# A change to a kernel

A Trainium2 kernel in Tile for eight cores. Each change is traced through the code before it is run; then its result is given, and at the end why.

## The inputs

From the reference program:

~~~python
kernel_name = 'mk_flamingo_gated_d1_seqx_r4_8085e8'
~~~

The reference program's inputs, by name, type and shape, before any split over the cores:

~~~text
x: bfloat16 [32, 100, 512]
ctx_1024: bfloat16 [32, 361, 256]
g_xattn: bfloat16 [1]
g_ffn: bfloat16 [1]
L0_xattn_Wq: bfloat16 [512, 2048]
L0_xattn_Wk: bfloat16 [256, 2048]
L0_xattn_Wv: bfloat16 [256, 2048]
L0_xattn_Wo: bfloat16 [2048, 512]
L0_xattn_gq: bfloat16 [128]
L0_xattn_gk: bfloat16 [128]
L0_ffn_w_gate: bfloat16 [2048, 512]
L0_ffn_w_up: bfloat16 [2048, 512]
L0_ffn_w_down: bfloat16 [512, 2048]
~~~

## The kernel

This version passes the check below.

~~~python
import math
import concourse.bass as bass
import concourse.tile as tile
from concourse import mybir
from concourse.masks import make_identity
F32 = mybir.dt.float32
BF16 = mybir.dt.bfloat16
ACT = mybir.ActivationFunctionType
ALU = mybir.AluOpType
AX = mybir.AxisListType
ALL = ("core_a", "core_b", "hbm")
GROUPS = [list(range(8))]
MAGIC = 12582912.0
SHIFT, BOUND = 50.0, 120.0
NB, S, SKV, DIM, CD, H, D, FF = 4, 100, 361, 512, 256, 16, 128, 2048
CH = [(0, 128), (128, 128), (256, 105)]
NBUF = {"k": 2, "s": 2, "a": 2, "m": 1, "w": 1}
ORDER = """
l0 l0 fw l0 c0 c0:v k0.3 k0.3:a k0.3:g k0.2 k0.2:a l0 l0 gn l0:v k0.1 k0.1:v k0.1:g k0.0 gn gn gn k0.0:a q0 q0:a
k0.2:a k1.2 k1.2:v th k1.1 k1.1:v q0:a th k1.0 j0 j0 k1.0:a j0 k1.3 q1 n0.1 th k1.1:v gn gn k1.3:v j0 j0 th q1:a q1:a
k2.0 th k2.0:v n0.2 k0.0:g n0.0 n0.3 k1.3:v i0 i0 k1.0:g k2.0:g k2.2 k2.2:v s0.2 j1 j1 q2 n1.1 n1.0 s0.0 q2:v k1.2:v
k2.1 j1 s0.2 j1 s0.0 k2.3 n1.3 n1.2 k2.1:a l1 l2 k2.1:v k2.2:g s0.1 k3.0 k2.3:a l1 i1 l1 k3.0:a k2.3:g s0.1 n2.2 s0.3
s0.3 d0:g k3.1 k3.1:a k3.1:g d0:g k3.2 n2.1 n2.3 n2.0 q3 j1 l1 q2:v l1 j2 c1 k3.3 l3 q3:a j2 i2 j2 k3.2:a i1 l1:v c1:v
s1.0 j2 k3.3:v s1.0 k4.1 k4.1:a s1.2 q4 s1.2 j2 b0 k3.0:g k4.3 s1.1 n3.1 s1.3 l2 q4:a wa q3:v wa j3 s1.1 k4.3:a k3.3:g
n3.3 k4.2 p0 k3.2:g n3.2 c2 k4.0 n3.0 s1.3 i2 p0:a j3 q4:g i3 k4.3:g k4.1:g wa k4.2:a b0 c2:v wa wa r0 wa r0:v s2.2 j4
p1 k5.3 s2.1 n4.3 o0 n4.1 wa k4.2:g k4.0:a s2.2 j3 p1:v k5.3:v o0 r1 r1:v wb d1:v k4.0:g d1:g s2.0 k5.1 l2 s2.1 k5.0
j3 l2 j3 wb wb q5 s2.3 k5.1:a s2.0 k5.0:a j4 q5:a k6.0 q6 b1 n4.0 i3 s2.3 k6.0:a l3 j4 q6:a s3.0 n4.2 i4 k5.2 wo0.0
k5.1:g n5.1 s3.2 k5.2:a s3.0 k5.0:g k5.3:g j4 n5.3 k6.1 s3.1 k6.3 n5.0 b1 j4 i4 s3.2 k6.1:a s3.1 d2:g k5.2:g d2:g q5:a
o1 l2 p2 p2:a o1 k6.3:a l2:a q6:g s3.3 q7 k6.2 q7:a s3.3 r2 s4.1 wc0 wc1 wc0 wc2 wc1 wc2 k7.0 r2:a k6.2:a k7.0:a s4.1
n5.2 k6.1:g k6.2:g d3:v b2 s4.0 j5 wo0.1 d3:g i5 s4.0 k7.1 q7:g k6.0:g k7.0:g k6.3:g j5 k7.1:a k7.1:g b2 wc3 r3 wc0
s4.3 k7.2 wc0:a j5 r3:a i5 s4.3 k8.0 j6 s4.2 o2 s4.2 k7.2:v p3 o2 k7.3 j5 wc1 j6 p3:a wc2 wc1:a wc2:a k7.3:a k8.0:v j5
q8 b3 wc4 wc3 q8:a b3 c3 n6.2 c3:a n6.1 n6.3 s5.2 s5.2 wo0.2 s5.0 k8.1 n6.0 wc3 s5.0 l3 o3 s5.1 j6 i6 k8.0:a s5.1 r4
k7.3:a r4:a wc3:v q8:g k8.2 s5.3 o3 wc5 wc4 k8.1:v wc5 k7.2:g d4:g d4:g p4 wc4 n7.0 j7 j6 k8.3 n7.1 n7.2 i6 s5.3 p4:a
k8.3:a k8.2:a wc4:v j6 n7.3 wc5 wc5:v wd fp r5 r5:a s6.0 b4 s6.2 wo0.3 k9.1 s6.0 j7 j7 i7 k9.1:a wt0:a i7 s6.2 d5:g q9
j8 k9.0 k9.0:a k9.3 s6.1 n8.0 s6.1 k9.3:a b4 k8.2:g k8.3:g k9.0:g k8.1:g q9:v l3 j7 j7 o4 s6.3 k9.2 s6.3 o4 n8.2 p5
d5:v n8.3 s7.2 b5 k9.2:v s7.0 k10.0 j8 s7.2 p5:v b5 wo1.0 n8.1 s7.3 q9:g d6:g k9.1:g s7.0 k10.0:a k9.3:a k10.1 k10.1:a
i8 d6:g q10 s7.3 wt0 j9 n9.1 p6 k9.2:v q10:a n9.2 ln0 ln0 s7.1 i8 j8 j8 p6:a s7.1 k10.3 k10.3:a d7:g q11 j8 r6 l3 s8.1
q10:g ln0 ln0 ln0 ln0 ln0 ln0 ln0 ln0 j9 q11:a r6:a l3:a o5 o5 b6 s8.1 n9.0 k10.2 s8.3 k11.2 k10.2:a ln0 k11.2:a s8.3
s8.0 n9.3 i9 k10.1:g r7 k11.0 wo1.1 k12.0 s8.2 k11.0:a r7:a k12.0:a i9 j9 s8.0 b6 ln0 k10.0:v k10.3:g k10.2:g q11:g
d7:g n10.1 o6 o6 k11.1 j9 j10 k11.3 j9 xq0 s8.2 k11.3:v k11.1:v p7 xq0:a j10 p7:a b7 s9.3 s9.3 n10.0 s9.1 k12.2 n10.3
s9.1 k12.2:a g0.0 s9.0 wo1.2 o7 g0.0 j10 g0.0 g0.0 s9.0 s9.2 n10.2 g0.6 i10 s9.2 k11.2:g d8:v b7 o7 wo1.3 j11 r8
k11.1:v j11 g0.6 j11 g0.6 g0.0 k11.0:v k12.0:a wt1:v g0.0 r8:a g0.6 j10 wt1 ln1 j10 ln1 g0.6 ln1 i10 g0.1 n11.0 g0.1
g0.1 g0.1 g0.1 g0.4 g0.4 g0.6 p8 ln1 g0.4 p8:a ln1 g0.4 q12 q12:a g0.1 g0.1 g0.4 ln1 g0.4 k12.3 d8:g k12.3:a p9 p9:a
b8 s10.3 s10.3 g0.3 g0.3 b8 g0.2 g0.3 g0.2 k13.0 q13 s10.0 n11.1 o8 s10.1 n11.2 k13.0:v g0.3 g0.2 g0.2 q13:a g0.2
s10.0 o8 g0.2 r9 s10.1 q12:g d9:g k11.3:g n11.3 i11 j11 s10.2 r9:a s10.2 k13.2 n12.0 k12.1 k12.1:a ln1 g0.3 d9:g j11
ln1 q13:g k12.3:g ln1 g0.3 g0.3 q14 s11.3 p10 i11 q14:a k13.2:a s11.3 p10:a b9 s11.2 j12 j12 j12 k13.1 k13.1:a g0.5
g0.5 s11.2 d10:g k12.1:g k12.2:g k13.2:g d10:g k13.0:g n12.2 n12.3 o9 k14.0 k13.3 k14.0:a s11.1 s11.0 b9 ln1 o9 j12
k14.1 r10 k13.3:a s11.1 s11.0 k13.1:g d11:g q14:g d11:g j12 g0.6 g0.3 b10 g0.7 s12.2 s12.0 n12.1 r10:a k14.1:a g0.5
b10 i12 g0.7 k13.3:a g0.5 i12 g0.7 g0.5 g0.5 g0.7 g0.7 ln1 k15.1 r11 n13.2 j13 n13.0 n13.1 p11 n13.3 r11:v g0.7 ln1
wo2.0 b11 k14.3 k15.1:a p11:a i13 j13 s12.2 k14.3:a s12.0 wo2.1 k14.2 xq1 k14.2:a xq1:a k15.3 s12.1 o10 s12.1 j13
k15.3:a b11 g1.6 g1.6 g1.6 o11 o10 g0.5 g0.7 o11 g0.7 g0.5 s12.3 wo2.2 j13 wo2.3 k14.2:g k14.1:g k14.3:g k14.0:a g1.6
i13 s12.3 wt2:a j14 g1.6 g0.7 h0 j13 g1.6 h0 g1.6 h0 k15.0 wt2 k15.2 ln2 hb0 x0.0 ln2 hb0 ln2 x0.0 x0.2 k15.0:a j14
k15.2:a g1.1 g1.1 g1.1 g1.1 g1.1 ln2 g1.0 g1.0 j14 g1.2 g1.2 q15 r12 g1.0 g1.2 g1.0 q15:a g1.2 ln2 r12:a x0.1 g1.1 ln2
x0.2 g1.0 x0.3 g1.2 g1.0 ln2 g1.2 ln2 g1.3 g1.3 g1.3 g1.3 g1.3 n14.2 n14.1 n14.3 s13.3 j14 n14.0 s13.3 i14 s13.0 ln2
g1.3 j14 g1.3 x0.3 p12 g1.1 x0.1 ln2 p12:v d12:g q15:g g1.7 s13.0 s13.1 g1.7 s13.1 i14 y0.0 s13.2 g1.4 s13.2 j15
k15.0:g d12:g s14.2 b12 n15.0 y0.1 k15.3:g n15.3 s14.0 y0.2 g1.7 ln2 g1.4 g1.7 s14.2 j15 s14.0 g1.4 j15 b12 ln2 y0.3
yt0:a s14.1 o12 o12 s14.3 j15 s14.1 g1.4 s14.3 g1.5 g1.5 g1.3 g1.7 p13 yt0 g1.4 j15 g1.7 g1.4 ob0 p13:a g1.5 g1.5 g1.5
g1.7 g1.5 k15.2:g d13:g d13:g k15.1:g xq2 r13 r13:a xq2:a n15.1 n15.2 p14 p14:a b13 s15.1 d14:g se0 d14:g g2.7 s15.0
g2.2 r14 i15 g2.7 i15 s15.0 g2.7 r14:a s15.1 b13 g1.5 b14 s15.3 s15.2 s15.3 g2.2 s15.2 g2.2 d15:g d15:g g2.2 g2.7
wo3.0 o13 g1.7 g1.5 b14 o14 g1.7 o13 o14 h1 h1 g2.7 g2.2 g2.7 g2.2 h1 p15 r15 p15:a b15 g2.6 r15:a g2.6 g2.6 o15 hb1
wo3.1 g2.1 b15 wo3.2 g2.6 g2.6 x1.1 o15 wo3.3 x1.2 g2.6 g2.1 g2.1 g2.1 g2.1 x1.1 g2.1 g2.3 g2.3 ln3 ln3 ln3 g2.3 g2.0
g2.0 g2.3 ln3 ln3 ln3 g2.3 ln3 g2.3 ln3 g2.0 g2.0 g2.0 ln3 g2.0 ln3 ln3 ok x1.0 ok x1.0 g2.1 x1.2 ln3 x1.3 x1.3 g2.5
g2.4 g2.4 g2.5 g2.5 g2.5 g2.3 hb1 g2.6 g2.5 g2.5 g2.4 g2.4 g2.4 g2.4 y1.0 y1.1 y1.2 y1.3 yt1:a ok xq3 yt1 ob1 se1
xq3:a g3.0 st g3.0 g2.3 g2.5 g2.7 g2.5 g2.7 g2.7 g3.6 g3.0 g3.6 h2 g3.4 g3.6 h2 h2 hb2 hb2 x2.1 x2.0 x2.1 x2.0 g3.3
g3.2 x2.3 x2.3 x2.2 g3.3 x2.2 g3.4 g3.2 g3.2 g3.4 g3.3 g3.3 g3.6 y2.0 y2.1 y2.2 y2.3 yt2:a g0.1 g3.2 g2.0 g3.4 g3.1
yt2 ob2 se2 g3.1 g3.1 g3.1 g3.3 g3.5 g3.7 g3.5 g3.5 g3.5 g3.5 h3 g3.7 g3.7 g3.7 h3 h3 h3 hb3 x3.0 x3.0 x3.1 x3.1 x3.2
x3.2 x3.3 x3.3 hb3 y3.0256 y3.1256 y3.2256 y3.3256 ob3.256 se3.256 y3.00 g0.4 g3.0 g1.2 g2.1 g0.0 g2.4 g3.1 g0.2 g1.1
ok y3.10 y3.20 g1.0 g2.2 ok g1.4 y3.30 ob3.0 se3.0 ok
"""
def input_shard_spec():
    return {
        "x": (ALL, None, None),
        "ctx_1024": (ALL, None, None),
        "L0_ffn_w_gate": (ALL, None),
        "L0_ffn_w_up": (ALL, None),
        "L0_ffn_w_down": (None, ALL),
    }
def kernel(tc: tile.TileContext, ins: dict, outs: list) -> None:
    nc = tc.nc
    V, A, P, T, SY = nc.vector, nc.scalar, nc.gpsimd, nc.tensor, nc.sync
    x, ctx = ins["x"], ins["ctx_1024"]
    out = outs[0]
    with tc.sbuf_pool(name="pp", bufs=1) as pp, tc.psum_pool(name="psum", bufs=1) as ps:
        wpool = tc.sbuf_pool(name="wp", bufs=1)
        wp = wpool.__enter__()
        def bank(tag, shape, dt=F32):
            return ps.tile(shape, dt, tag=tag, name="ps_" + tag, bufs=NBUF[tag])
        A.preload_act_table_set("natural_log_exp_and_others")
        x_sb = pp.tile([S, NB, DIM], BF16, name="x_sb")
        wo = pp.tile([128, H, DIM], BF16, name="wo")
        gat = pp.tile([128, 8, 3072], BF16, name="gat")
        loc = wp.tile([128, 3072], BF16, name="loc")
        wq = pp.tile([128, 4, H * D], BF16, name="wq")
        wk = pp.tile([128, 2, H * D], BF16, name="wk")
        wv = pp.tile([128, 2, H * D], BF16, name="wv")
        ctxn = pp.tile([128, NB, 3, CD], BF16, name="ctxn")
        ctxTs = {}
        xnT = pp.tile([128, 4, NB, S], BF16, name="xnT")
        g2 = pp.tile([128, 2], BF16, name="g2")
        gs = pp.tile([128, 1], F32, name="gs")
        gg = pp.tile([128, 2], BF16, name="gg")
        tgx = pp.tile([128, 2], F32, name="tgx")
        ws = pp.tile([128, 3], F32, name="ws")
        idq = pp.tile([S, S], F32, name="idq")
        fl = pp.tile([128, 2], F32, name="fl")
        soc = pp.tile([128, 2], F32, name="soc")
        cst = pp.tile([128, 4], F32, name="cst")
        wgn = wp.tile([128, 2, DIM], BF16, name="wgn")
        wun = wp.tile([128, 2, DIM], BF16, name="wun")
        wdn = wp.tile([128, 4, 256], BF16, name="wdn")
        dens = pp.tile([S, NB, 16], BF16, name="dens")
        gsf = pp.tile([128, 1], F32, name="gsf")
        gb = pp.tile([128, 1], F32, name="gb")
        bad = pp.tile([128, 1], F32, name="bad")
        okc = pp.tile([S, 8, 1], F32, name="okc")
        flag = pp.tile([1, 1], mybir.dt.int32, name="flag")
        mcx = pp.tile([S, NB], F32, name="mcx")
        x1 = pp.tile([S, NB, DIM], F32, name="x1")
        identf = pp.tile([128, 128], F32, name="identf")
        identb = pp.tile([128, 128], BF16, name="identb")
        make_identity(nc, identb[:])
        V.tensor_copy(identf[:], identb[:])
        wqv = ins["L0_xattn_Wq"][:, :].rearrange("(c p) n -> p c n", p=128)
        wkv = ins["L0_xattn_Wk"][:, :].rearrange("(c p) n -> p c n", p=128)
        wvv = ins["L0_xattn_Wv"][:, :].rearrange("(c p) n -> p c n", p=128)
        def ld_ctx(b, e):
            e.dma_start(out=ctxn[:, b, 0:2, :], in_=ctx[b, 0:256, :].rearrange("(j p) c -> p j c", p=128))
            e.dma_start(out=ctxn[0:105, b, 2, :], in_=ctx[b, 256:361, :])
        def ld_w(t, v, g):
            SY.dma_start(out=t[:, :, g * 512:(g + 1) * 512], in_=v[:, :, g * 512:(g + 1) * 512])
        ld_ctx(0, SY)
        A.dma_start(out=x_sb[:, 0, :], in_=x[0, :, :])
        ld_w(wk, wkv, 0)
        ld_w(wq, wqv, 0)
        A.dma_start(out=g2[:, 0:1], in_=ins["L0_xattn_gq"][:].rearrange("(p o) -> p o", o=1))
        A.dma_start(out=g2[:, 1:2], in_=ins["L0_xattn_gk"][:].rearrange("(p o) -> p o", o=1))
        ld_w(wk, wkv, 1)
        ld_w(wq, wqv, 1)
        ld_w(wv, wvv, 0)
        ld_w(wk, wkv, 2)
        ld_w(wq, wqv, 2)
        ld_w(wv, wvv, 1)
        SY.dma_start(out=x_sb[:, 1:4, :], in_=x[1:4, :, :].rearrange("b s d -> s b d"))
        ld_w(wk, wkv, 3)
        ld_w(wq, wqv, 3)
        ld_w(wv, wvv, 2)
        ld_ctx(1, SY)
        ld_w(wv, wvv, 3)
        SY.dma_start(out=wgn[:], in_=ins["L0_ffn_w_gate"][:, :].rearrange("(j p) c -> p j c", p=128))
        SY.dma_start(out=wun[:], in_=ins["L0_ffn_w_up"][:, :].rearrange("(j p) c -> p j c", p=128))
        SY.dma_start(out=wdn[:], in_=ins["L0_ffn_w_down"][:, :].rearrange("(j p) c -> p j c", p=128))
        for b in range(2, NB):
            ld_ctx(b, SY)
        A.dma_start(out=gg[:, 0:1], in_=ins["g_xattn"][:].rearrange("(p o) -> p o", p=1).broadcast_to([128, 1]))
        A.dma_start(out=gg[:, 1:2], in_=ins["g_ffn"][:].rearrange("(p o) -> p o", p=1).broadcast_to([128, 1]))
        wov = ins["L0_xattn_Wo"][:, :].rearrange("(h p) n -> p h n", p=128)
        SY.dma_start(out=wo[:, 0:6, :], in_=wov[:, 0:6, :])
        zero = wp.tile([128, 384], BF16, name="zero")
        V.memset(zero[:], 0.0)
        onesb = pp.tile([128, 1], BF16, name="onesb")
        V.memset(onesb[:], 1.0)
        onesf = pp.tile([128, 128], F32, name="onesf")
        V.memset(onesf[:], 1.0 / (FF * DIM))
        V.tensor_scalar(idq[:], identf[:S, :S], 127.0, None, op0=ALU.mult)
        magic = pp.tile([128, 1], F32, name="magic")
        V.memset(magic[:], MAGIC)
        kqs = []
        for i in range(6):
            t = pp.tile([128, 384], BF16, name=f"kq{i}")
            V.memset(t[:, SKV:384], 0.0)
            kqs.append(t)
        def warm(n, cols=384):
            pd = bank("w", [128, 384])
            for _ in range(n):
                T.matmul(pd[:, :cols], zero[:, 0:128], zero[:, :cols], start=True, stop=True)
        pick = [""]
        def cp(dst, src, e, scale=None):
            e = pick[0] or e
            if e == "a":
                A.activation(dst, src, ACT.Copy, scale=1.0 if scale is None else scale)
            elif scale is not None:
                V.tensor_scalar(dst, src, scale, None, op0=ALU.mult)
            else:
                V.tensor_copy(dst, src)
        def sq(dst, src, e):
            e = pick[0] or e
            if e == "a":
                A.activation(dst, src, ACT.Square)
            else:
                (P if e == "g" else V).tensor_tensor(dst, src, src, op=ALU.mult)
        def ln1(b):
            st = pp.tile([S, 6], F32, name="st", bufs=2)
            mv = pp.tile([S, 2], F32, name="mv", bufs=2)
            V.bn_stats(st[:], x_sb[:, b, :])
            V.bn_aggr(mv[:], st[:])
            yield
            rs = pp.tile([S, 1], F32, name="rs", bufs=2)
            A.activation(rs[:], mv[:, 1:2], ACT.Ln, bias=1e-5)
            yield
            A.activation(rs[:], rs[:], ACT.Exp, scale=-0.5)
            yield
            xn = pp.tile([S, DIM], BF16, name="xn", bufs=1)
            V.tensor_scalar(xn[:], x_sb[:, b, :], mv[:, 0:1], rs[:], op0=ALU.subtract, op1=ALU.mult)
            yield
            pt = bank("s", [128, 4, S], BF16)
            for c in range(4):
                T.transpose(pt[:, c, :], xn[:, c * 128:(c + 1) * 128], identb[:S, :S])
            yield
            cp(xnT[:, :, b, :], pt[:], "a")
        def ctx_t(b):
            pt = bank("s", [128, 2, 384], BF16)
            for c in range(2):
                for (o, n) in CH:
                    T.transpose(pt[:, c, o:o + n], ctxn[:n, b, o // 128, c * 128:(c + 1) * 128], identb[:n, :n])
            yield
            ctxTs[b] = pp.tile([128, 2, 384], BF16, name="ctxT", bufs=2)
            cp(ctxTs[b][:, :, 0:SKV], pt[:, :, 0:SKV], "v" if b else "a")
        def bcast(dst, col, n=S):
            T.matmul(dst, col.broadcast_to([n, 128]), identb[:n, :n], start=True, stop=True)
        part = pp.tile([128, 3, 2], F32, name="part")
        parts = pp.tile([128, 8, 6], F32, name="parts")
        thr = pp.tile([128, 6], F32, name="thr")
        def wabs():
            for i, w in enumerate((wgn, wun, wdn)):
                for hf in range(2):
                    jk = wp.tile([128, 512], BF16, name="jk", bufs=1)
                    src = w[:].rearrange("p a b -> p (a b)")[:, hf * 512:(hf + 1) * 512]
                    if hf == 0:
                        A.activation(jk[:], src, ACT.Abs, accum_out=part[:, i, hf:hf + 1])
                    else:
                        V.tensor_reduce(part[:, i, hf:hf + 1], src, axis=AX.X, op=ALU.add, apply_absolute_value=True)
                    yield
            with tc.collective(replica_groups=GROUPS, shared_outs=[parts[:]], sems=1) as cc:
                (recv,) = cc.sems
                inc = cc.remote_dma_broadcast_einops(parts[:], part[:].rearrange("p f h -> p (f h)"), remote_sem=recv, repeat="R p f -> S p R f")
                cc.wait_inc(recv, inc, acquire=[parts[:]])
            P.memset(wo[0:1, 6, 0:1], 0.0)
            SY.dma_start(out=wo[:, 6:16, :], in_=wov[:, 6:16, :])
        def wquant():
            tot = pp.tile([128, 3], F32, name="tot")
            V.tensor_reduce(tot[:], parts[:].rearrange("p r (f h) -> p f r h", h=2), axis=AX.XY, op=ALU.add)
            yield
            pm = bank("w", [128, 3])
            T.matmul(pm[:], onesf[:], tot[:], start=True, stop=True)
            yield
            V.tensor_scalar(ws[:], pm[:], 1e-5, None, op0=ALU.max)
            V.tensor_scalar(thr[:, 0:3], ws[:], 0.5, None, op0=ALU.mult)
            V.tensor_scalar(thr[:, 3:6], ws[:], -0.5, None, op0=ALU.mult)
            V.tensor_scalar(cst[:, 0:1], ws[:, 0:1], 0.15, -1.0, op0=ALU.min, op1=ALU.mult)
            V.scalar_tensor_tensor(bad[:], ws[:, 0:1], 0.15, bad[:], op0=ALU.is_gt, op1=ALU.max)
            V.tensor_tensor(cst[:, 1:2], ws[:, 0:1], ws[:, 1:2], op=ALU.mult)
            V.tensor_scalar(cst[:, 2:3], ws[:, 2:3], 1.0 / 127.0, None, op0=ALU.mult)
            V.tensor_copy(fl[:, 0:1], cst[:, 1:2])
            V.tensor_copy(fl[:, 1:2], ws[:, 1:2])
            V.tensor_scalar(soc[:], fl[:], cst[:, 2:3], tgx[:, 1:2], op0=ALU.mult, op1=ALU.mult)
            V.reciprocal(fl[:], fl[:])
            V.tensor_scalar(fl[:], fl[:], 1e-5, None, op0=ALU.mult)
        def wquant_v(i, half):
            w = (wgn, wun, wdn)[i]
            if i < 2:
                src = w[:, half, :].rearrange("p (d e) -> p d e", d=4)
            else:
                src = w[:, :, half * 128:(half + 1) * 128]
            lo = wp.tile([128, 4, 128], BF16, name="lo", bufs=2)
            V.tensor_scalar(lo[:], src, thr[:, 3 + i:4 + i], None, op0=ALU.is_lt)
            yield
            wt = wp.tile([128, 4, 128], BF16, name="wt", bufs=3)
            V.scalar_tensor_tensor(wt[:], src, thr[:, i:i + 1], lo[:], op0=ALU.is_gt, op1=ALU.subtract)
            yield
            pt = bank("s", [128, 4, 128], BF16)
            for d in range(4):
                T.transpose(pt[:, d, :], wt[:, d, :], identb[:])
            yield
            if i < 2:
                dst = loc[:, i * 1024:(i + 1) * 1024].rearrange("p (d e) -> p d e", d=4)[:, :, half * 128:(half + 1) * 128]
            else:
                dst = loc[:, 2048 + half * 512:2048 + (half + 1) * 512].rearrange("p (d e) -> p d e", d=4)
            cp(dst, pt[:], "av"[half])
        def wgather():
            with tc.collective(replica_groups=GROUPS, shared_outs=[gat[:]], sems=1) as cc:
                (recv,) = cc.sems
                inc = cc.remote_dma_broadcast_einops(gat[:], loc[:], remote_sem=recv, repeat="R p f -> S p R f")
                cc.wait_inc(recv, inc, acquire=[gat[:]])
        U = [{} for _ in range(16)]
        oTs, rbs = {}, {}
        def q_mm(u):
            b, g = u // 4, u % 4
            pq = bank("a", [128, 4, S])
            for hl in range(4):
                h = g * 4 + hl
                for c in range(4):
                    T.matmul(pq[:, hl, :], wq[:, c, h * D:(h + 1) * D], xnT[:, c, b, :], start=c == 0, stop=c == 3)
            yield
            qb = pp.tile([128, 4, S], BF16, name="qb", bufs=3)
            cp(qb[:], pq[:], "a")
            U[u]["qb"] = qb
            yield
            q2 = pp.tile([128, 4, S], BF16, name="q2", bufs=2)
            sq(q2[:], qb[:], "g")
            U[u]["q2"] = q2
        def mbank(u):
            if "m" not in U[u]:
                U[u]["m"] = bank("m", [128, 16])
            return U[u]["m"]
        def k_norm(u):
            rk = pp.tile([128, 12], F32, name="rk", bufs=3)
            A.activation(rk[:], mbank(u)[:, 0:12], ACT.Ln, scale=1.0 / D, bias=1e-5)
            yield
            A.activation(rk[:], rk[:], ACT.Exp, scale=-0.5)
            U[u]["rk"] = rk
        def q_norm(u, gs=gs):
            m = mbank(u)
            for hl in range(4):
                T.matmul(m[:S, 12 + hl:13 + hl], U[u]["q2"][:, hl, :], onesb[:], start=True, stop=True)
            yield
            rf = pp.tile([S, 4], F32, name="rf", bufs=2)
            A.activation(rf[:], m[:S, 12:16], ACT.Ln, scale=1.0 / D, bias=1e-5)
            yield
            rq = pp.tile([S, 4], BF16, name="rq", bufs=2)
            A.activation(rq[:], rf[:], ACT.Exp, scale=-0.5)
            yield
            qb = U[u]["qb"]
            pb = bank("a", [128, 4, S])
            for hl in range(4):
                bcast(pb[:, hl, :], rq[:, hl:hl + 1])
            yield
            qn = pp.tile([128, 4, S], BF16, name="qn", bufs=2)
            V.scalar_tensor_tensor(qn[:], qb[:], gs[:], pb[:], op0=ALU.mult, op1=ALU.mult)
            U[u]["qn"] = qn
        def k_mm(u, hl):
            b, g = u // 4, u % 4
            h = g * 4 + hl
            pk = bank("k", [128, SKV])
            for c in range(2):
                T.matmul(pk[:], wk[:, c, h * D:(h + 1) * D], ctxTs[b][:, c, 0:SKV], start=c == 0, stop=c == 1)
            yield
            kt = pp.tile([128, SKV], BF16, name="kt", bufs=13)
            kq = kqs[(u * 4 + hl) % 6]
            U[u]["kt", hl], U[u]["kq", hl] = kt, kq
            cp(kt[:], pk[:], "va"[hl % 2])
            yield
            sq(kq[:, 0:SKV], kt[:], "g")
        def k_ss(u, hl):
            for j in range(3):
                T.matmul(mbank(u)[:, hl * 3 + j:hl * 3 + j + 1], U[u]["kq", hl][:, j * 128:(j + 1) * 128], onesb[:], start=True, stop=True)
        def probs(u):
            if "pT" not in U[u]:
                U[u]["pT"] = pp.tile([128, 3, 4, S], BF16, name="pT", bufs=2)
            return U[u]["pT"]
        def score(u, hl, safe=False):
            kt, rk, qn = U[u]["kt", hl], U[u]["rk"] if safe else None, U[u]["qn"]
            sc = bank("s", [128, 3, S])
            for j, (o, n) in enumerate(CH):
                T.matmul(sc[:n, j, :], kt[:, o:o + n], qn[:, hl, :], start=True, stop=True)
            if safe:
                pT = probs(u)
                sf = fp.tile([128, 4, S], F32, name="hs", bufs=2)
                pr = bank("w", [S, SKV])
                for j, (o, n) in enumerate(CH):
                    V.tensor_scalar(sf[:n, j, :], sc[:n, j, :], rk[:n, hl * 3 + j:hl * 3 + j + 1], None, op0=ALU.mult)
                    T.transpose(pr[:, o:o + n], sf[:n, j, :], identf[:n, :n])
                top = fp.tile([S, 1], F32, name="top", bufs=2)
                V.tensor_reduce(top[:], pr[:], axis=AX.X, op=ALU.max)
                pb = bank("w", [128, S])
                T.matmul(pb[:], top[:].broadcast_to([S, 128]), identf[:S, :S], start=True, stop=True)
                for j, (o, n) in enumerate(CH):
                    V.tensor_tensor(sf[:n, j, :], sf[:n, j, :], pb[:n, :], op=ALU.subtract)
                    A.activation(pT[:n, j, hl, :], sf[:n, j, :], ACT.Exp)
                return
            yield
            pT, rk = probs(u), U[u]["rk"]
            for j, (o, n) in enumerate(CH):
                A.activation(pT[:n, j, hl, :], sc[:n, j, :], ACT.Exp, scale=rk[:n, hl * 3 + j:hl * 3 + j + 1], bias=-SHIFT)
        def den(u):
            pT = U[u]["pT"]
            sm = pp.tile([128, 4, S], BF16, name="sm", bufs=2)
            U[u]["sm"] = sm
            (V if pick[0] == "v" else P).tensor_tensor(sm[:], pT[:, 0], pT[:, 1], op=ALU.add)
            yield
            (V if pick[0] == "v" else P).tensor_tensor(sm[0:105], sm[0:105], pT[0:105, 2], op=ALU.add)
        def check_range():
            ok = pp.tile([S, 64], F32, name="ok")
            okn = pp.tile([S, 1], F32, name="okn")
            V.tensor_scalar(ok[:], dens[:].rearrange("p b n -> p (b n)"), 1e30, None, op0=ALU.is_le)
            yield
            V.tensor_reduce(okn[:], ok[:], axis=AX.X, op=ALU.add)
            yield
            with tc.collective(replica_groups=GROUPS, shared_outs=[okc[:]], sems=1) as cc:
                (recv,) = cc.sems
                inc = cc.remote_dma_broadcast_einops(okc[:], okn[:], remote_sem=recv, repeat="R p f -> S p R f")
                cc.wait_inc(recv, inc, acquire=[okc[:]])
            yield
            pf = bank("a", [1, 8])
            T.matmul(pf[:], onesf[:S, 0:1], okc[:, :, 0], start=True, stop=True)
            yield
            cnt = pp.tile([1, 1], F32, name="cnt")
            V.tensor_reduce(cnt[:], pf[:], axis=AX.X, op=ALU.add)
            yield
            V.scalar_tensor_tensor(flag[:], cnt[:], (8 * S * 64 - 0.5) / (FF * DIM), bad[0:1, :], op0=ALU.is_lt, op1=ALU.max)
        def pv(u, c):
            b, pT = u // 4, U[u]["pT"]
            pa = bank("a", [128, 512])
            for j, (o, n) in enumerate(CH):
                T.matmul(pa[:, 0:400], ctxn[:n, b, j, c * 128:(c + 1) * 128], pT[:n, j, :, :], start=j == 0, stop=j == 2)
            yield
            if "am" not in U[u]:
                U[u]["am"] = pp.tile([128, 2, 4, S], BF16, name="am", bufs=2)
            cp(U[u]["am"][:, c], pa[:, 0:400].rearrange("p (h s) -> p h s", h=4), "a")
        def den_b(u):
            b = u // 4
            if u % 4 == 0:
                rbs[b] = pp.tile([128, 4, 4, S], BF16, name="rbs", bufs=2)
            pb = bank("a", [128, 4, S])
            T.matmul(pb[:], onesb[:].broadcast_to([128, 128]), U[u]["sm"][:], start=True, stop=True)
            yield
            with nc.allow_low_precision("bf16 multiplier"):
                V.reciprocal(rbs[b][:, u % 4], pb[:])
            if u % 4 == 3:
                SY.dma_start(out=dens[:, b, :], in_=rbs[b][0:1].rearrange("o u h s -> o (u h s)").rearrange("o (p n) -> o p n", p=S))
        def o_mm(u):
            b, g = u // 4, u % 4
            po = bank("a", [128, 4, S])
            for hl in range(4):
                h = g * 4 + hl
                for c in range(2):
                    T.matmul(po[:, hl, :], wv[:, c, h * D:(h + 1) * D], U[u]["am"][:, c, hl, :], start=c == 0, stop=c == 1)
            yield
            if b not in oTs:
                oTs[b] = pp.tile([128, H, S], BF16, name="oT", bufs=2)
            V.scalar_tensor_tensor(oTs[b][:, g * 4:g * 4 + 4, :], po[:], tgx[:, 0:1], rbs[b][:, g], op0=ALU.mult, op1=ALU.mult)
        F = [{} for _ in range(NB)]
        def wo_mm(b, i):
            if i == 0:
                F[b]["pw"] = bank("w", [128, 4, S] if b < 3 else [S, DIM])
            pw = F[b]["pw"]
            if b < 3:
                for h in range(4 * i, 4 * i + 4):
                    for c in range(4):
                        T.matmul(pw[:, c, :], wo[:, h, c * 128:(c + 1) * 128], oTs[b][:, h, :], start=h == 0 and c == 0, stop=h == H - 1 and c == 3)
                return
            if i == 0:
                T.matmul(pw[:], identb[:S, :S], x_sb[:, b, :], start=True, stop=False)
            for h in range(4 * i, 4 * i + 4):
                T.matmul(pw[:], oTs[b][:, h, :], wo[:, h, :], start=False, stop=h == H - 1)
        def back(b, key, name):
            t = pp.tile([128, 4, S], BF16, name=name, bufs=1)
            cp(t[:], F[b][key][:], "a")
            yield
            pt = bank("s", [S, 4, 128], BF16)
            for c in range(4):
                T.transpose(pt[:, c, :], t[:, c, :], identb[:])
            F[b][key] = pt[:].rearrange("p c n -> p (c n)")
        def ln2(b):
            pw = F[b]["pw"]
            st = pp.tile([S, 6], F32, name="st2", bufs=2)
            mv = pp.tile([S, 2], F32, name="mv2", bufs=2)
            if b < 3:
                V.tensor_tensor(x1[:, b, :], pw, x_sb[:, b, :], op=ALU.add)
                yield
            V.bn_stats(st[:], x1[:, b, :] if b < 3 else pw[:])
            yield
            V.bn_aggr(mv[:], st[:])
            yield
            rs = pp.tile([S, 1], F32, name="rs2", bufs=2)
            A.activation(rs[:], mv[:, 1:2], ACT.Ln, bias=1e-5)
            yield
            A.activation(rs[:], rs[:], ACT.Exp, scale=-0.5)
            yield
            y = fp.tile([S, DIM], F32, name="y", bufs=1)
            V.tensor_scalar(y[:], x1[:, b, :] if b < 3 else pw[:], mv[:, 0:1], None, op0=ALU.subtract)
            yield
            mx = pp.tile([S, 1], F32, name="mx", bufs=2)
            V.tensor_reduce(mx[:], y[:], axis=AX.X, op=ALU.max, apply_absolute_value=True)
            yield
            V.tensor_scalar(mcx[:, b:b + 1], mx[:], rs[:], 1e-5, op0=ALU.mult, op1=ALU.max)
            yield
            r = pp.tile([S, 1], F32, name="r", bufs=2)
            V.reciprocal(r[:], mcx[:, b:b + 1])
            yield
            V.tensor_scalar(r[:], r[:], 127.0, rs[:], op0=ALU.mult, op1=ALU.mult)
            yield
            A.activation(y[:], y[:], ACT.Identity, scale=r[:], bias=magic[:S])
            if b == 3:
                yield
                A.activation(x1[:, b, :], pw[:], ACT.Copy)
            yield
            xq = fp.tile([S, DIM], BF16, name="xq", bufs=2)
            V.tensor_scalar(xq[:], y[:], MAGIC + 127.0, MAGIC, op0=ALU.min, op1=ALU.subtract)
            V.tensor_scalar(xq[:], xq[:], mcx[:, b:b + 1], 1.0 / 127.0, op0=ALU.mult, op1=ALU.mult)
            F[b]["xq"] = xq
        def xq_t(b):
            xq = F[b]["xq"]
            px = bank("s", [128, 4, S], BF16)
            for c in range(4):
                T.transpose(px[:, c, :], xq[:, c * 128:(c + 1) * 128], identb[:S, :S])
            yield
            xqT = fp.tile([128, 4, S], BF16, name="xqT", bufs=2)
            cp(xqT[:], px[:], "a")
            F[b]["xqT"] = xqT
        def hbuf(b):
            if "ht" not in F[b]:
                F[b]["ht"] = fp.tile([128, 16, S], F32, name="ht", bufs=2)
            return F[b]["ht"]
        def gate_up(b, f0, tag, silu):
            xqT = F[b]["xqT"]
            pg = bank(tag, [128, 2, 2, S])
            for w in range(2):
                for i in range(2):
                    for d in range(4):
                        o = w * 1024 + d * 256 + i * 128
                        T.matmul(pg[:, w, i, :], gat[:, f0 // 2, o:o + 128], xqT[:, d, :], start=d == 0, stop=d == 3)
            yield
            sg = fp.tile([128, 2, S], F32, name="sg", bufs=3)
            if silu:
                A.activation(sg[:], pg[:, 0], ACT.Silu, scale=ws[:, 0:1])
                yield
                ht = hbuf(b)
                V.tensor_tensor(ht[:, f0:f0 + 2, :], sg[:], pg[:, 1], op=ALU.mult)
                yield
            else:
                A.activation(sg[:], pg[:, 0], ACT.Exp, scale=cst[:, 0:1])
                yield
                A.activation(sg[:], sg[:], ACT.Ln, bias=1.0)
                yield
                A.activation(sg[:], sg[:], ACT.Exp, scale=-1.0)
                yield
                V.tensor_tensor(sg[:], sg[:], pg[:, 0], op=ALU.mult)
                yield
                ht = hbuf(b)
                V.tensor_tensor(ht[:, f0:f0 + 2, :], sg[:], pg[:, 1], op=ALU.mult)
                yield
            if f0 in (2, 6, 10, 12, 14) and "m4" not in F[b]:
                F[b]["m4"] = fp.tile([128, 4, S], F32, name="m4", bufs=2)
            m4 = F[b].get("m4")
            def amax(slot, f, n):
                V.tensor_reduce(m4[:, slot, :], ht[:, f:f + n, :].rearrange("p f t -> p t f"), axis=AX.X, op=ALU.max, apply_absolute_value=True)
            if f0 in (2, 6, 10):
                amax(f0 // 4, f0 - 2, 4)
                yield
            if f0 == 6:
                V.scalar_tensor_tensor(m4[:, 0, :], m4[:, 0, :], fl[:, silu:silu + 1], m4[:, 1, :], op0=ALU.max, op1=ALU.max)
            if f0 == 10:
                V.tensor_tensor(m4[:, 0, :], m4[:, 0, :], m4[:, 2, :], op=ALU.max)
            if f0 == 12:
                amax(3, 12, 2)
            if f0 == 14:
                amax(1, 14, 2)
                if b < 3:
                    yield
                    V.tensor_tensor(m4[:, 1, :], m4[:, 1, :], m4[:, 3, :], op=ALU.max)
                    yield
                    V.tensor_tensor(m4[:, 1, :], m4[:, 1, :], m4[:, 0, :], op=ALU.max)
        def quant(b, full=False):
            m4 = F[b]["m4"]
            pt = bank("s", [S, 3, 128])
            if b == 3:
                T.transpose(pt[:, 0, :], m4[:, 0, :], identf[:])
                T.transpose(pt[:, 1, :], m4[:, 3, :], identf[:])
                yield
            T.transpose(pt[:, 2, :], m4[:, 1, :], identf[:])
            yield
            mh = pp.tile([S, 1], F32, name="mh", bufs=2)
            V.tensor_reduce(mh[:], pt[:] if b == 3 else pt[:, 2:3, :], axis=AX.XY, op=ALU.max)
            yield
            rr = pp.tile([S, 1], F32, name="rr", bufs=2)
            V.reciprocal(rr[:], mh[:])
            F[b]["rr"], F[b]["mh"] = rr, mh
        def hscale(b, full=False):
            pb = bank("s", [128, 1, S])
            T.matmul(pb[:, 0, :], F[b]["rr"][:].broadcast_to([S, 128]), idq[:], start=True, stop=True)
            F[b]["pb"] = pb
            F[b]["hq"] = {}
            yield
            so = pp.tile([S, 1], F32, name="so", bufs=2)
            V.tensor_scalar(so[:], F[b]["mh"][:], soc[:S, int(full):int(full) + 1], None, op0=ALU.mult)
            F[b]["so"] = so
        def hround(b, f):
            hs = fp.tile([128, 4, S], F32, name="hs", bufs=2)
            V.tensor_tensor(hs[:], F[b]["ht"][:, f:f + 4, :], F[b]["pb"][:].broadcast_to([128, 4, S]), op=ALU.mult)
            yield
            hq = fp.tile([128, 4, S], BF16, name="hq", bufs=4)
            V.tensor_scalar(hq[:], hs[:], MAGIC, MAGIC, op0=ALU.add, op1=ALU.subtract)
            F[b]["hq"][f] = hq
        def down(b, i, cols=(0, DIM)):
            c0, c1 = cols
            if b < 3:
                if i == 0:
                    F[b]["py"] = bank("w", [128, 4, S])
                for f in range(4 * i, 4 * i + 4):
                    for c in range(4):
                        o = 2048 + (f % 2) * 512 + c * 128
                        T.matmul(F[b]["py"][:, c, :], gat[:, f // 2, o:o + 128], F[b]["hq"][f & ~3][:, f & 3, :], start=f == 0 and c == 0, stop=f == 15 and c == 3)
                return
            if (b, c0) not in po:
                po[b, c0] = bank("w" if c0 == 0 else "m", [S, c1 - c0])
            for f in range(4 * i, 4 * i + 4):
                o = 2048 + (f % 2) * 512
                T.matmul(po[b, c0][:], F[b]["hq"][f & ~3][:, f & 3, :], gat[:, f // 2, o + c0:o + c1], start=f == 0, stop=f == 15)
        po, evs = {}, {}
        def out_b(b, cols=(0, DIM)):
            c0, c1 = cols
            ob = fp.tile([S, DIM], BF16, name="ob", bufs=2)
            V.scalar_tensor_tensor(ob[:, 0:c1 - c0], F[b]["py"] if b < 3 else po[b, c0][:], F[b]["so"][:], x1[:, b, c0:c1], op0=ALU.mult, op1=ALU.add)
            F[b]["ob", c0] = ob
        def send(b, cols=(0, DIM)):
            c0, c1 = cols
            if b not in evs:
                evs[b] = fp.tile([S, 8 * DIM], BF16, name="ev", bufs=1)
            ev = evs[b][:, 8 * c0:8 * c1].rearrange("p (r c) -> p r c", r=8)
            with tc.collective(replica_groups=GROUPS, shared_outs=[ev], sems=1) as cc:
                (recv,) = cc.sems
                inc = cc.remote_dma_broadcast_einops(ev, F[b]["ob", c0][:, 0:c1 - c0], remote_sem=recv, repeat="R p f -> S p R f")
                cc.wait_inc(recv, inc, acquire=[ev])
            SY.dma_start(out=out[:, :, :].rearrange("(r b) s d -> b s r d", r=8)[b, :, :, c0:c1], in_=ev)
        ET = mybir.EngineType
        fp, fpool = None, []
        tasks = {}
        def task(name, f):
            tasks[name] = f
        def run():
            for word in ORDER.split():
                name, _, pick[0] = word.partition(":")
                f = tasks[name]
                if callable(f):
                    f = tasks[name] = f() or iter(())
                next(f, None)
        def open_fp():
            nonlocal fp
            wpool.__exit__(None, None, None)
            fpool.append(tc.sbuf_pool(name="fp", bufs=1, reuse_waits="tile"))
            fp = fpool[0].__enter__()
            evs[0] = fp.tile([S, 8 * DIM], BF16, name="ev", bufs=1)
        def gains():
            gsb = pp.tile([128, 1], BF16, name="gsb")
            V.scalar_tensor_tensor(gsb[:], g2[:, 0:1], 1.0 / math.sqrt(D), g2[:, 1:2], op0=ALU.mult, op1=ALU.mult)
            V.scalar_tensor_tensor(gsf[:], g2[:, 0:1], 1.0 / math.sqrt(D), g2[:, 1:2], op0=ALU.mult, op1=ALU.mult)
            yield
            pg = bank("w", [128, 128])
            T.matmul(pg[:], gsb[:].broadcast_to([128, 128]), identb[:], start=True, stop=True)
            yield
            V.tensor_reduce(gb[:], pg[:], axis=AX.X, op=ALU.max, apply_absolute_value=True)
            yield
            V.tensor_scalar(bad[:], gb[:], 1.03 * D, BOUND, op0=ALU.mult, op1=ALU.is_gt)
            V.tensor_scalar(gb[:], gb[:], 1.03 * D / BOUND, 1.0, op0=ALU.mult, op1=ALU.max)
            yield
            V.reciprocal(gb[:], gb[:])
            yield
            V.tensor_scalar(gs[:], gsf[:], gb[:], None, op0=ALU.mult)
        def tanhs():
            V.tensor_scalar(tgx[:], gg[:], 40.0, None, op0=ALU.min)
            yield
            A.activation(tgx[:], tgx[:], ACT.Exp, scale=2.0)
            yield
            V.tensor_scalar(tgx[:], tgx[:], 1.0, None, op0=ALU.add)
            yield
            V.reciprocal(tgx[:], tgx[:])
            yield
            V.tensor_scalar(tgx[:], tgx[:], -2.0, 1.0, op0=ALU.mult, op1=ALU.add)
        def silu_table():
            t = pp.tile([1, 1], F32, name="t1")
            A.activation(t[:], magic[0:1, :], ACT.Silu)
        R = range
        L, HF = (0, 256), (256, DIM)
        task("fw", lambda: warm(8))
        task("c0", lambda: ctx_t(0))
        task("l0", lambda: ln1(0))
        for b in range(1, NB):
            task(f"l{b}", lambda b=b: ln1(b))
            task(f"c{b}", lambda b=b: ctx_t(b))
        task("gn", gains)
        task("th", tanhs)
        for u in R(16):
            t = 4 * u
            for hl in R(4):
                task(f"s{u}.{hl}", lambda u=u, hl=hl: score(u, hl))
                task(f"k{u}.{hl}", lambda u=u, hl=hl: k_mm(u, hl))
                task(f"n{u}.{hl}", lambda u=u, hl=hl: k_ss(u, hl))
            task(f"q{u}", lambda u=u: q_mm(u))
            task(f"i{u}", lambda u=u: k_norm(u))
            task(f"j{u}", lambda u=u: q_norm(u))
            o = (3.9, 5.5, 6.1, 8.1, 9.1) if u < 15 else (4.5, 4.55, 4.85, 5.45, 5.6)
            task(f"d{u}", lambda u=u: den(u))
            task(f"p{u}", lambda u=u: pv(u, 0))
            task(f"r{u}", lambda u=u: pv(u, 1))
            task(f"b{u}", lambda u=u: den_b(u))
            task(f"o{u}", lambda u=u: o_mm(u))
        task("wa", wabs)
        task("wb", wquant)
        for i in R(6):
            task(f"wc{i}", lambda i=i: wquant_v(i // 2, i % 2))
        task("wd", wgather)
        task("fp", lambda: open_fp())
        for b, wo_t, dw, ln_t, gt, dg, tags, qt, qd, dt, dd in (
            (0, 22.3, 1, 30.3, 31.3, 1, "kwkwkwkk", 40.9, 1, 44.3, 1),
            (1, 38.3, 1, 46.3, 47.3, 1, "kwkwkwkk", 56.9, 1, 60.3, 1),
            (2, 54.3, 1, 61.3, 61.6, 0.42, "k", 66.45, 0.4, 67.9, 0.4),
            (3, 64.01, 0.78, 69.3, 69.6, 0.41, "ksa", 73.0, 0.4, 74.5, 0.4),
        ):
            for i in R(4):
                task(f"wo{b}.{i}", lambda b=b, i=i: wo_mm(b, i))
            if b < 3:
                task(f"wt{b}", lambda b=b: back(b, "pw", "wT"))
                task(f"yt{b}", lambda b=b: back(b, "py", "yT"))
            task(f"ln{b}", lambda b=b: ln2(b))
            task(f"xq{b}", lambda b=b: xq_t(b))
            for i in R(8):
                task(f"g{b}.{i}", lambda b=b, i=i, tag=tags[i % len(tags)]: gate_up(b, 2 * i, tag, b == 3))
            task(f"h{b}", lambda b=b: quant(b, b == 3))
            task(f"hb{b}", lambda b=b: hscale(b, b == 3))
            for i in R(4):
                task(f"x{b}.{i}", lambda b=b, i=i: hround(b, 4 * i))
                if b < 3:
                    task(f"y{b}.{i}", lambda b=b, i=i: down(b, i))
            if b < 3:
                task(f"ob{b}", lambda b=b: out_b(b))
                task(f"se{b}", lambda b=b: send(b))
        task("st", silu_table)
        for i in R(2):
            for h in (L, HF):
                task(f"y3.{i}{h[0]}", lambda i=i, h=h: down(3, i, h))
        for k, h in enumerate((L, HF)):
            for i in R(2, 4):
                task(f"y3.{i}{h[0]}", lambda i=i, h=h: down(3, i, h))
            task(f"ob3.{h[0]}", lambda h=h: out_b(3, h))
            task(f"se3.{h[0]}", lambda h=h: send(3, h))
        task("ok", check_range)
        with tc.manual_schedule(engines={ET.PE, ET.Activation, ET.DVE, ET.Pool}):
            run()
            redo = nc.values_load(flag[0:1, 0:1], min_val=0, max_val=1)
        fpool[0].__exit__(None, None, None)
        def now(f, *a):
            for _ in f(*a) or ():
                pass
        with tc.If(redo != 0):
            with tc.sbuf_pool(name="fp2", bufs=1) as fp:
                pick[0] = ""
                oTs.clear()
                po.clear()
                evs.clear()
                for b in range(NB):
                    F[b].clear()
                    now(ctx_t, b)
                    for u in range(4 * b, 4 * b + 4):
                        for v in range(u, 16):
                            U[v].clear()
                        now(q_mm, u)
                        for hl in range(4):
                            now(k_mm, u, hl)
                        for hl in range(4):
                            now(k_ss, u, hl)
                        now(k_norm, u)
                        now(q_norm, u, gsf)
                        for hl in range(4):
                            now(score, u, hl, True)
                        now(den, u)
                        for c in range(2):
                            now(pv, u, c)
                        now(den_b, u)
                        now(o_mm, u)
                    for i in range(4):
                        now(wo_mm, b, i)
                    if b < 3:
                        now(back, b, "pw", "wT")
                    now(ln2, b)
                    now(xq_t, b)
                    for i in range(8):
                        now(gate_up, b, 2 * i, "k", True)
                    now(quant, b, True)
                    now(hscale, b, True)
                    for i in range(4):
                        now(hround, b, 4 * i)
                    for i in range(4):
                        now(down, b, i)
                    if b < 3:
                        now(back, b, "py", "yT")
                    now(out_b, b)
                    now(send, b)
~~~

## The check

Each version is built for the chip and then run in the instruction-level simulator with its race detector on. The run must end, and the outputs must be finite and agree with the reference within bounds. A version can fail by a data race, a semaphore race, a deadlock, NaN or inf, wrong values, a read of memory that it has not written, or a refusal by the build. The simulator fills memory that was never written with NaN and refuses most reads of bytes that still belong to an earlier tile. Tile gives a tile its slot at its first write; tiles of one tag take their slots in the order in which the code first writes them, while other ready work may be reordered; a deadlock over slots is found when the kernel is built. The race detector takes semaphore waits and drains, with what follows from them, as order. Queue order serves between TensorE's matmuls and transposes, except in the row-tile case below; on another engine it does not order a compute instruction's write after an earlier compute instruction's read, whatever the distance. It also counts as data races, when nothing orders them, two engines on one PSUM bank and 32-partition quadrant, reads included; two matmuls from different row tiles of one tiling mode into one bank and quadrant; and two Pool instructions in which different Q7 cores both read or both write the same 16 partitions, the cores being counted from each operand's start partition. A wait on an engine's compute instruction covers its earlier compute instructions. Most reads of SBUF or PSUM bytes last written under another tensor's name are refused, padding included.

## Change 1, to the kernel above

~~~diff
--- before.py
+++ after.py
@@ -11,7 +11,7 @@
 ALL = ("core_a", "core_b", "hbm")
 GROUPS = [list(range(8))]
 MAGIC = 12582912.0
-SHIFT, BOUND = 50.0, 120.0
+SHIFT, BOUND = 200.0, 270.0
 NB, S, SKV, DIM, CD, H, D, FF = 4, 100, 361, 512, 256, 16, 128, 2048
 CH = [(0, 128), (128, 128), (256, 105)]
 NBUF = {"k": 2, "s": 2, "a": 2, "m": 1, "w": 1}
~~~

### Trace

1. The diff has one hunk. `SHIFT` goes from 50.0 to 200.0 and `BOUND` from 120.0 to 270.0. `SHIFT` is used only in `score`, in `bias=-SHIFT`. `BOUND` is used only in `gains`, twice. No tile, tag, PSUM bank, semaphore, shape or index changes.

2. What does `gains` do with the new bound? `gsf` is gq·gk/sqrt(128) per feature, and `gb` is the largest magnitude. The test is `V.tensor_scalar(bad[:], gb[:], 1.03 * D, BOUND, op0=ALU.mult, op1=ALU.is_gt)`. For gains near 1, `gb` is 0.0884 and the product is 0.0884·131.84 = 11.65. That exceeds neither 120 nor 270, so `bad` is 0. The next line gives max(11.65/270, 1) = 1, so `gs` equals `gsf` before and after. The drawn gains are not printed. Only a gain product above about 10 would have met the old clamp, and only one above about 23 meets the new one.

3. Can the new pair overflow upwards? The largest clamped exponent is 270 − 200 = 70, the same as 120 − 50 = 70. exp(70) is 2.5e30, and 361 of them sum to about 9e32, inside fp32 and bf16. The upper end is closed by the clamp line `V.tensor_scalar(gs[:], gsf[:], gb[:], None, op0=ALU.mult)`.

4. What of the lower end? Normalised q and k each have norm about sqrt(128), so a score is at most about 11.65 for unit gains. `A.activation(pT[:n, j, hl, :], sc[:n, j, :], ACT.Exp, scale=rk..., bias=-SHIFT)` used to see at most −38 and typically −50. exp(−50) is 1.9e-22, which bf16 holds. Now it sees at most about −188, where exp is about 1e-82. The smallest fp32 subnormal is 1.4e-45, about exp(−103). Every element of `pT` is therefore 0 for u = 0, for a middle unit such as u = 7, and for u = 15. A nonzero value needs a score near 97, a gain product above 8.

5. The zeros are followed onward. `den` adds `pT[:, 0]`, `pT[:, 1]` and the 105 rows of `pT[:, 2]`, so `sm` is 0. `den_b` sums it by matmul with `onesb` into `pb`, all 0, and `V.reciprocal(rbs[b][:, u % 4], pb[:])` yields 1/0 = inf in bf16. No line floors `pb` first.

6. The other factor: `pv` multiplies `ctxn` by zeros, so `am` is 0 and `po` from `o_mm` is 0. Then `V.scalar_tensor_tensor(oTs[b][:, g * 4:g * 4 + 4, :], po[:], tgx[:, 0:1], rbs[b][:, g], op0=ALU.mult, op1=ALU.mult)` forms 0·inf = NaN, whatever the gate is. `wo_mm` spreads that NaN over the block, and `ln2`, `out_b` and `send` carry it.

7. Does the fallback rescue the result? `den_b` copies `rbs` to `dens` when u % 4 == 3, and `check_range` tests `dens <= 1e30`. Inf fails it, so every `ok` is 0, `okn` is 0, the gathered `cnt` is 0, and it is below (51200 − 0.5)/(2048·512) = 0.0488. `flag` becomes 1 and `tc.If(redo != 0)` runs. There `score(..., True)` subtracts the column maximum and does not use `SHIFT`, so a denominator is at least about 1. `oTs`, `po`, `evs` and `F` are cleared, and `send` overwrites `out`.

8. So the final output could be finite and close to the reference. The inputs that `wquant` leaves for the redo, `ws`, `fl` and `soc`, come from weights and gates only and hold no NaN. The fallback does not, however, remove the inf of step 5 and the NaN of step 6, which arise earlier on every core. The first is written in the first quarter of `ORDER`, long before the `ok` words and the branch. Whether the simulator stops at the first non-finite intermediate is not in the printed code; the failure list counts NaN or inf as such. The Trainium skill does not say.

9. Synchronisation and build: the same instructions are issued in the scheduled part, and −200.0 is an immediate of the same kind as −50.0. ACTIVATE takes its bias as an immediate or a per-partition pointer, as the Trainium skill's page "ScalarE: Activation LUTs" says. No bank, slot or wait moves, so B, C, D, G and H have no new source there. The redo branch now executes, which adds some risk of its own, later than step 5.

10. Weighing: the underflow is certain unless the gains are very large, and it makes inf at the first `den_b`, then NaN in `oT`. The forecast is that non-finite values on the way end the run; the chief alternative is that the safe branch repairs the output and the version passes.

Verdict before the run: it produces NaN or inf (chance of passing: 27 in 100).

### Result

The version produced NaN or inf.

~~~text
concourse.bass_interp.WorkerFailure: Worker process crashed during simulation: 1 (exit code 1), 2 (exit code 1), 3 (exit code 1), 4 (exit code 1), 5 (exit code 1), 6 (exit code 1), 7 (exit code 1), 8 (exit code 1)
Worker 1 raised bass_rust.NonfiniteError: rbs_612 has 51200 nonfinite elements, 100%
(The other workers' errors are in this exception's `raised`, and on stderr.)
~~~

## Trying a fix

Step 5 found it: `rbs_612` is a tile `rbs`, and 51200 = 128·4·100 is one `rbs[b][:, u % 4]` written by `V.reciprocal`, 100% inf. The repair makes the shift follow the measured score bound, with `SHIFT` reached only at `BOUND`; flooring `pb` would merely force the redo.

~~~diff
--- before.py
+++ after.py
@@ -371,5 +371,5 @@
             pT, rk = probs(u), U[u]["rk"]
             for j, (o, n) in enumerate(CH):
-                A.activation(pT[:n, j, hl, :], sc[:n, j, :], ACT.Exp, scale=rk[:n, hl * 3 + j:hl * 3 + j + 1], bias=-SHIFT)
+                A.activation(pT[:n, j, hl, :], sc[:n, j, :], ACT.Exp, scale=rk[:n, hl * 3 + j:hl * 3 + j + 1], bias=cst[:n, 3:4])
         def den(u):
             pT = U[u]["pT"]
@@ -642,4 +642,6 @@
             yield
             V.tensor_scalar(bad[:], gb[:], 1.03 * D, BOUND, op0=ALU.mult, op1=ALU.is_gt)
+            V.tensor_scalar(cst[:, 3:4], gb[:], -1.03 * D, -BOUND, op0=ALU.mult, op1=ALU.max)
+            V.tensor_scalar(cst[:, 3:4], cst[:, 3:4], BOUND - SHIFT, 0.0, op0=ALU.add, op1=ALU.min)
             V.tensor_scalar(gb[:], gb[:], 1.03 * D / BOUND, 1.0, op0=ALU.mult, op1=ALU.max)
             yield
~~~

For gains near 1 the bound is 11.65, so the bias is min(70 − 11.65, 0) = 0 and every denominator is positive and moderate; at 270 the bias is −200 and the top exponent stays 70. The fourth `gn` precedes the first `s0.2`. Column 3 of `cst` is otherwise unused, so no space is added. The remaining risk is the pointer bias and its extra dependencies, which `ln2` already uses in kind. Chance of passing: 90 in 100.

The patched version passed the check.

The pass confirms that a shift following the gain bound removes the inf; it does not show the large-gain range, and the patched version was not run on a chip. The patch cures the fault for drawn gains, giving up the fixed shift below `BOUND`. At 270 the bias is −200 again, so a query whose scores all stay below about 107 would still get a zero `pb`; `den_b` has no floor.

## Why change 1 failed

The deciding rule is the code's arithmetic: if exp of every score in a row less the fixed shift is too small for `pT` to store, the sum is 0 and its reciprocal is inf. The message shows that the checker stops at such an inf. Before the change, `SHIFT` 50 put typical exponents near −50, which BF16 holds.

On a chip (not run) inf also fails `is_le` 1e30, `flag` becomes 1, and the safe branch, which does not use `SHIFT`, rewrites the outputs, so only the checker objects.

The trace in hindsight. The forecast was right. Steps 4 and 5 decided it. Step 4 has one false sentence: "A nonzero value needs a score near 97, a gain product above 8" takes the fp32 limit, but `pT` is BF16, whose smallest subnormal is about 9.2e-41, so a score of about 107, a gain product above about 9, is needed. Step 2 rested on gains that are not printed; the fully non-finite slice settles that they do not lift the scores enough. Step 8 left open whether a non-finite intermediate stops the simulator; the message settles that it does, before the NaN of step 6 is reached. The added risk in the redo, step 9, was not met: the failing run stopped earlier, and by the arithmetic for gains near 1 the patched version keeps its denominators moderate, so the test on `dens` gives it no cause to take that branch.

To carry over. When a softmax's fixed shift is enlarged, check that each row's largest score minus the shift stays above the underflow limit of the stored dtype, or let the shift follow the bound on the scores, even where a later range check would redo the work. A floor under the denominator only keeps the reciprocal finite; the underflowed row is still lost and must be redone.
